# A change to a kernel

A Trainium2 kernel in raw Bass. Each change is traced through the code before it is run; then its result is given, and at the end why.

## The inputs

From the reference program:

~~~python
kernel_name = 'mk_cond_resid_d2_seqx_r2_2ab1ba'
_drawn_inputs = setup_inputs
def setup_inputs(seed: int=0):
    np.random.seed(seed)
    _w = jnp.asarray
    def _rec_inputs():
        import jax
        import jax.numpy as jnp
        _rk = jax.random.key(seed)
        x = -0.000125 + 0.9999 * jax.random.normal(jax.random.fold_in(_rk, 1), (16, 512, 512), jnp.float32)
        _lenS = 512 - jax.random.randint(jax.random.fold_in(_rk, 7), (16,), 0, max(1, 512 // 4) + 1, jnp.int32)
        _lenS2 = 512 - jax.random.randint(jax.random.fold_in(_rk, 8), (16,), 0, max(1, 512 // 4) + 1, jnp.int32)
        cond_512 = 0.00782532 + 1.00527 * jax.random.normal(jax.random.fold_in(_rk, 11), (16, 256), jnp.float32)
        return (x, cond_512)
    x, cond_512 = _rec_inputs()
    def _L0_cond_setup():
        import jax, jax.numpy as jnp
        import numpy as np
        IN_DIM = 512
        OUT_DIM = 512
        MU_DIM = 256
        K = 30
        key = jax.random.key(seed)
        k1, k2, k3, k4, k5 = jax.random.split(key, 5)
        B, S = (16, 1024)
        x = jax.random.normal(k1, (B, S, IN_DIM), dtype=jnp.float32)
        mu = jax.random.normal(k2, (B, MU_DIM), dtype=jnp.float32)
        W_dec = jax.random.normal(k3, (MU_DIM, (IN_DIM + 1) * K), dtype=jnp.float32) / np.sqrt(MU_DIM)
        b_dec = jax.random.normal(k4, ((IN_DIM + 1) * K,), dtype=jnp.float32) * 0.01
        V = jax.random.normal(k5, (K, OUT_DIM), dtype=jnp.float32) / np.sqrt(K)
        return {'x': x, 'mu': mu, 'W_dec': W_dec, 'b_dec': b_dec, 'V': V}
    _L0_cond_all = _L0_cond_setup()
    _L0_cond_in = {k: v for k, v in _L0_cond_all.items() if k in ('W_dec', 'b_dec', 'V')}
    del _L0_cond_all
    def _L1_cond_setup():
        import jax, jax.numpy as jnp
        import numpy as np
        W_DIM = 256
        CLAMP = 256.0
        key = jax.random.key(seed)
        ks = jax.random.split(key, 6)
        B, L, C = (8, 4096, 512)
        return {'x': jax.random.normal(ks[0], (B, L, C), dtype=jnp.float32), 'w': jax.random.normal(ks[1], (B, W_DIM), dtype=jnp.float32), 'weight': jax.random.normal(ks[2], (C, C), dtype=jnp.float32), 'bias': jax.random.normal(ks[3], (C,), dtype=jnp.float32), 'affine_w': jax.random.normal(ks[4], (C, W_DIM), dtype=jnp.float32), 'affine_b': jnp.ones((C,), dtype=jnp.float32)}
    _L1_cond_all = _L1_cond_setup()
    _L1_cond_in = {k: v for k, v in _L1_cond_all.items() if k in ('weight', 'bias', 'affine_w', 'affine_b')}
    del _L1_cond_all
    return {'x': x, 'cond_512': cond_512, 'L0_cond_W_dec': _L0_cond_in['W_dec'], 'L0_cond_b_dec': _L0_cond_in['b_dec'], 'L0_cond_V': _L0_cond_in['V'], 'L1_cond_weight': _L1_cond_in['weight'], 'L1_cond_bias': _L1_cond_in['bias'], 'L1_cond_affine_w': _L1_cond_in['affine_w'], 'L1_cond_affine_b': _L1_cond_in['affine_b']}
def setup_inputs(seed=0):
    import zlib
    import numpy as np
    out = dict(_drawn_inputs(seed))
    spreads = {'L1_cond_affine_b': (1.0, 0.2)}
    factors = {'L0_cond_b_dec': 5.667}
    for name, (base, spread) in spreads.items():
        noise = np.random.default_rng([zlib.crc32(name.encode()), seed]).standard_normal(out[name].shape)
        drawn = base * np.exp(spread * noise) if base else spread * noise
        out[name] = jnp.asarray(drawn.astype(out[name].dtype))
    for name, factor in factors.items():
        out[name] = (out[name] * factor).astype(out[name].dtype)
    return out
~~~

## The kernel

This version passes the check below. Parts that the changes do not touch are left out, as marked.

~~~python
from contextlib import ExitStack
import concourse.bass as bass
from concourse import mybir
fp32 = mybir.dt.float32
fp32r = mybir.dt.float32r
ALU = mybir.AluOpType
ACT = mybir.ActivationFunctionType
P = 128
def build(nc, x, cond, w_dec, b_dec, v_mat, weight, bias, affine_w, affine_b, out):
    B, S, C = x.shape
    MU = cond.shape[1]
    K = v_mat.shape[0]
    CT, TT, MT = C // P, S // P, MU // P
    GR = P // 4
# ... lines 15 to 18 left out
    CHUNKS = 8
    CHUNK = TILE_COLS // CHUNKS
    DEC_BUFS = 3
    BG = P // CT
    KB = 4
    U_BANKS = -(-K // KB)
    NT = TT
    ctx = ExitStack()
    with ctx:
# ... lines 28 to 31 left out
        def sem(name):
            return ctx.enter_context(nc.semaphore(name))
# ... lines 34 to 36 left out
        cond_t = sb("cond_t", [P, MT, BG])
        affb_col = sb("affb_col", [P, CT])
        dec = [sb(f"dec{n}", [P, MT, CT, CHUNK]) for n in range(DEC_BUFS)]
        u_rows = sb("u_rows", [P, TILE_COLS])
        dec_last = sb("dec_last", [P, MT, K])
        dec_last4 = sb("dec_last4", [P, MT, 4, GR])
# ... lines 43 to 47 left out
        v_stat = sb("v_stat", [P, C], fp32r)
        vt_hi = sb("vt_hi", [P, CT, P], fp32r)
        vt_lo = sb("vt_lo", [P, CT, P], fp32r)
        va_stat = sb("va_stat", [P, C], fp32r)
        w_hi = sb("w_hi", [P, CT, C], fp32r)
        w_lo = sb("w_lo", [P, CT, C], fp32r)
# ... lines 54 to 57 left out
        d_rows = sb("d_rows", [B, C])
        d_dram = nc.dram_tensor("d_dram", [B, C], fp32, kind="Internal").ap()
        d_all = [sb(f"d_all{n}", [P, C]) for n in range(2)]
        bias_all = sb("bias_all", [P, C])
        S0, U0, TAB = 0, CT, CT + 1
        tab_all = sb("tab_all", [P, B, TAB])
        tab = [sb(f"tab{n}", [P, TAB]) for n in range(2)]
        x_in = [sb(f"x_in{n}", [P, TT, C]) for n in range(2)]
        xt_hi = sb("xt_hi", [P, CT, S], fp32r)
        xt_lo = sb("xt_lo", [P, CT, S], fp32r)
        h_stack = sb("h_stack", [P, S], fp32r)
        xm_hi = [sb(f"xm_hi{n}", [P, CT, S], fp32r) for n in range(2)]
# ... lines 70 to 76 stand in the diff
        h_ps = pb("h_ps", [P, S])
        y_ps = [pb(f"y_ps{n}", [P, S]) for n in range(2)]
# ... lines 79 to 85 stand in the diff
        affb_loaded = sem("affb_loaded")
        bias_loaded = sem("bias_loaded")
        d_stored = sem("d_stored")
        d_loaded = [sem(f"d_loaded{n}") for n in range(2)]
# ... lines 90 to 96 stand in the diff
        ident_ready = sem("ident_ready")
        last_ready = sem("last_ready")
        setup_pe = sem("setup_pe")
        setup_act = sem("setup_act")
        setup_dve = sem("setup_dve")
        u_made = sem("u_made")
        u_in_rows = sem("u_in_rows")
        u_turned = sem("u_turned")
        u_kept = sem("u_kept")
        tab_ready = sem("tab_ready")
        u_hi_done = sem("u_hi_done")
        u_stat_ready = sem("u_stat_ready")
        xt_done = sem("xt_done")
        xt_hi_done = sem("xt_hi_done")
        xt_lo_done = sem("xt_lo_done")
        h_done = sem("h_done")
        h_hi_done = sem("h_hi_done")
        h_stacked = sem("h_stacked")
        x1_done = sem("x1_done")
        xm_hi_done = sem("xm_hi_done")
        xm_lo_done = sem("xm_lo_done")
        rank_done = sem("rank_done")
        x1_made = sem("x1_made")
        y_done = sem("y_done")
        y_scaled = sem("y_scaled")
        biased = sem("biased")
# ... lines 123 to 128 stand in the diff
        dec_v = w_dec.rearrange("(m p) n -> p m n", p=P)
# ... lines 130 to 136 stand in the diff
            for half in range(2):
                step(B // 2 - 1, half, seen=2, last=half == 1)
        @block.sync
        def _(eng):
            def load_dec(q):
                if q >= DEC_BUFS:
# ... lines 143 to 168 stand in the diff
                if not last:
                    eng.wait_ge(out_ready, NT * (b + 1))
                    eng.dma_start(out_v[b], x1[half][:, :, :]).then_inc(out_stored[half], 16)
                else:
                    for t in range(NT):
                        if t < NT - 1:
                            eng.wait_ge(out_ready, NT * b + t + 1)
                        else:
# ... lines 177 to 182 stand in the diff
        @block.scalar
        def _(eng):
            eng.dma_start(affb_rows[:, :], affine_b.rearrange("(t p) -> t p", p=P)).then_inc(affb_loaded, 16)
            eng.dma_start(dec_last[:, :, :], dec_v[:, :, C * K:(C + 1) * K]).then_inc(last_loaded, 16)
            eng.dma_start(bdec_col[:, :, :], b_dec[0:C * K].rearrange("(t p k) -> p t k", p=P, k=K))\
                .then_inc(bdec_loaded, 16)
            eng.wait_ge(zeroed, 2)
            for g in range(4):
                eng.dma_start(v_raw[g * GR:g * GR + K, :], v_mat).then_inc(v_loaded, 16)
            for g in range(3):
                eng.dma_start(bdec_last[g * GR:g * GR + K, :],
                              b_dec[C * K:(C + 1) * K].rearrange("(k a) -> k a", a=1)).then_inc(bdec_loaded, 16)
            eng.dma_start(bias_all[:, :], bias.partition_broadcast(P)).then_inc(bias_loaded, 16)
            eng.wait_ge(zeroed, 3)
            eng.wait_ge(setup_pe, 1)
            eng.activation(cond_t[:, :, 0:B], h_ps[:, 0:MT * B].rearrange("p (m b) -> p m b", m=MT),
                           ACT.Identity)
            eng.activation(affb_col[:, :], h_ps[:, MT * B:MT * B + CT], ACT.Identity)\
                .then_inc(setup_act, 1)
            for m in range(MT):
                eng.wait_ge(setup_pe, 2 + m)
                eng.activation(affine_t[:, m, :], y_ps[m][:, :], ACT.Identity).then_inc(setup_act, 1)
            for c in range(CT):
                eng.wait_ge(setup_pe, 5 + c)
                eng.activation(w_hi[:, c, :], xt_ps[:, c, :], ACT.Identity).then_inc(setup_act, 1)
# ... lines 208 to 223 stand in the diff
                for c in range(CT):
                    eng.wait_ge(x1_done, CT * (b - 1) + c + 1)
                    eng.activation(xm_hi[half][:, c, :], xt_ps[:, c, :], ACT.Identity,
                                   scale=tab[half][:, S0 + c:S0 + c + 1]).then_inc(xm_hi_done, 1)
            def prepare(turn, half):
                b = 2 * turn + half
                eng.activation(u_stat[half][:, :, 0:3, :],
                               u_all[:, b, :, :].unsqueeze(2).broadcast_to([P, CT, 3, GR]), ACT.Identity)\
                    .then_inc(u_hi_done, 1)
                eng.activation(tab[half][:, :], tab_all[:, b, :], ACT.Identity).then_inc(tab_ready, 1)
            def keep_rows(q):
                eng.wait_ge(u_made, q + 1)
                eng.activation(u_rows[:, q * CHUNK:(q + 1) * CHUNK], y_ps[q % 2][:, 0:CHUNK], ACT.Identity)\
                    .then_inc(u_in_rows, 1)
            split_xt(0, 0)
            for c in range(CT):
                eng.wait_ge(xt_lo_done, c + 1)
                eng.activation(xm_hi[0][:, c, :], xt_ps[:, c, :], ACT.Identity,
                               scale=tab_all[:, 0, S0 + c:S0 + c + 1]).then_inc(xm_hi_done, 1)
            eng.wait_ge(setup_dve, 7)
            eng.activation(inv[:, :], var[:, :], ACT.Sqrt).then_inc(setup_act, 1)
            keep_rows(0)
            eng.wait_ge(v_loaded, 16 * 4)
            eng.activation(v_stat[:, :], v_raw[:, :], ACT.Identity).then_inc(setup_act, 1)
            keep_rows(1)
            eng.wait_ge(setup_pe, 11)
            for c in range(CT):
                last = eng.activation(vt_hi[:, c, :], r_ps[:, c * P:(c + 1) * P], ACT.Identity,
# ... lines 252 to 268 stand in the diff
                if last:
                    return
                split_xt(*nxt)
                stack_h(*nxt)
# ... lines 273 to 278 stand in the diff
            eng.wait_ge(setup_act, 1)
            eng.wait_ge(setup_pe, 4)
            s_view = tab_all[:, :, S0:S0 + CT].rearrange("p b c -> p c b")
            eng.scalar_tensor_tensor(s_view, r_ps[:, 0:CT * B].rearrange("p (c b) -> p c b", c=CT), GAIN,
                                     affb_col[:, :].unsqueeze(2).broadcast_to([P, CT, B]),
                                     ALU.mult, ALU.add).then_inc(setup_dve, 1)
            eng.wait_ge(setup_dve, 1)
            eng.tensor_tensor(style_sq[:, :, :], s_view, s_view, ALU.mult).then_inc(setup_dve, 1)
            for c in range(CT):
# ... lines 288 to 305 stand in the diff
                for c in range(CT):
                    eng.wait_ge(xm_hi_done, CT * b + c + 1)
# ... lines 308 to 324 stand in the diff
                if t == 0:
                    eng.wait_ge(d_loaded[half], 16 * (turn + 1))
                if seen >= 1:
                    eng.wait_ge(out_ready, n - NT + 1)
                eng.wait_ge(y_done, n + 1)
                eng.tensor_tensor(y[:, t, :], bank or y_ps[t % 2][:, :], d_all[half][:, :], ALU.mult)\
                    .then_inc(y_scaled, 1)
            def clip(turn, half, t):
                eng.wait_ge(biased, NT * (2 * turn + half) + t + 1)
                eng.tensor_scalar(y[:, t, :], y[:, t, :], CLAMP, -CLAMP, ALU.min, ALU.max).then_inc(clipped, 1)
            split_xt(0, 0)
            for c in range(CT):
                eng.wait_ge(xm_hi_done, c + 1)
                eng.scalar_tensor_tensor(xm_lo[0][:, c, :], xt_ps[:, c, :], tab_all[:, 0, S0 + c:S0 + c + 1],
                                         xm_hi[0][:, c, :].bitcast(fp32), ALU.mult, ALU.subtract)\
                    .then_inc(xm_lo_done, 1)
            eng.wait_ge(setup_pe, 9)
            eng.tensor_scalar(var[:, :], r_ps[0:B, :], EPS, None, ALU.add).then_inc(setup_dve, 1)
            eng.wait_ge(setup_act, 12)
            eng.reciprocal(inv[:, :], inv[:, :]).then_inc(setup_dve, 1)
            eng.wait_ge(setup_dve, 8)
            eng.tensor_tensor(newton[:, :], inv[:, :], inv[:, :], ALU.mult).then_inc(setup_dve, 1)
            eng.wait_ge(setup_dve, 9)
            eng.tensor_tensor(newton[:, :], newton[:, :], var[:, :], ALU.mult).then_inc(setup_dve, 1)
            eng.wait_ge(setup_dve, 10)
            eng.tensor_scalar(newton[:, :], newton[:, :], -0.5, 1.5, ALU.mult, ALU.add)\
                .then_inc(setup_dve, 1)
            eng.wait_ge(setup_dve, 11)
            eng.tensor_tensor(d_rows[:, :], inv[:, :], newton[:, :], ALU.mult).then_inc(setup_dve, 1)
            eng.wait_ge(setup_pe, 10)
            eng.wait_ge(bdec_loaded, 16 * 4)
            eng.tensor_scalar(tab_all[:, :, U0:U0 + 1], h_ps[:, 0:B].unsqueeze(2), bdec_last[:, 0:1], None,
                              ALU.add).then_inc(setup_dve, 1)
            group1 = slice(GR, 2 * GR)
            eng.wait_ge(setup_act, 13)
            eng.tensor_tensor(v_stat[group1, :], v_raw[group1, :], v_stat[group1, :].bitcast(fp32),
                              ALU.subtract).then_inc(setup_dve, 1)
            eng.wait_ge(setup_act, 14)
            for c in range(CT):
                last = eng.scalar_tensor_tensor(vt_lo[:, c, :], r_ps[:, c * P:(c + 1) * P],
# ... lines 365 to 373 stand in the diff
                eng.wait_ge(u_turned, n + 1)
                eng.tensor_tensor(
                    u_all[:, :, :, k0:k0 + ranks].rearrange("p b t k -> p k t b"),
# ... lines 377 to 400 stand in the diff
                make_x1(turn, half, 3, seen)
                if seen >= 1:
                    clip(*prev, 3)
                scale_y(turn, half, 0, seen)
                if not last:
                    split_xt(*nxt)
                clip(turn, half, 0)
                scale_y(turn, half, 1, seen)
                if not last:
                    stack_h(*nxt)
                clip(turn, half, 1)
                scale_y(turn, half, 2, seen)
                if not last:
                    split_x1(*nxt)
                    make_x1(*nxt, 0, seen + 1)
                    make_x1(*nxt, 1, seen + 1)
                clip(turn, half, 2)
                scale_y(turn, half, 3, seen)
                if not (isinstance(turn, int) and turn == B // 2 - 1):
                    u_low(turn + 1, half)
                if last:
                    t, n = NT - 1, NT * B
                    eng.wait_ge(y_scaled, n)
                    eng.tensor_tensor(y[:, t, :], y[:, t, :], bias_all[:, :], ALU.add).then_inc(biased, 1)
                    clip(turn, half, t)
                    eng.wait_ge(clipped, n)
                    eng.tensor_tensor(x1[half][:, t, :], x1[half][:, t, :], y[:, t, :], ALU.add)\
                        .then_inc(last_out_ready, 1)
            run_steps(eng, step)
        @block.gpsimd
        def _(eng):
# ... lines 432 to 442 left out
            eng.tensor_copy(dec_last4[:, :, 0:3, 0:K],
                            dec_last[:, :, :].unsqueeze(2).broadcast_to([P, MT, 3, K])).then_inc(last_ready, 1)
            eng.wait_ge(bias_loaded, 16)
            def add_bias(turn, half, t):
                eng.wait_ge(y_scaled, NT * (2 * turn + half) + t + 1)
                eng.tensor_tensor(y[:, t, :], y[:, t, :], bias_all[:, :], ALU.add).then_inc(biased, 1)
            def finish(turn, half, t):
                b = 2 * turn + half
                eng.wait_ge(x1_made, NT * b + t + 1)
                eng.wait_ge(clipped, NT * b + t + 1)
# ... lines 453 to 465 stand in the diff
            eng.wait_ge(ident_ready, 2)
            eng.wait_ge(cond_loaded, 16)
            for m in range(MT):
                eng.transpose(h_ps[:, m * B:(m + 1) * B], cond_rows[:, m * P:(m + 1) * P], ident[0:B, 0:B])
            eng.wait_ge(affb_loaded, 16)
# ... lines 471 to 478 stand in the diff
                                          tile_position=(0, t * BG))
                last.then_inc(u_made, 1)
            eng.wait_ge(affine_loaded, 16)
            for m in range(MT):
                for c in range(CT):
                    last = eng.transpose(y_ps[m][:, c * P:(c + 1) * P], affine_rows[:, c, m * P:(m + 1) * P],
                                         ident[:, :])
                last.then_inc(setup_pe, 1)
            eng.wait_ge(setup_act, 3)
            for c in range(CT):
                for m in range(MT):
                    last = eng.matmul(r_ps[:, c * B:(c + 1) * B], affine_t[:, m, c * P:(c + 1) * P],
                                      cond_t[:, m, 0:B], start=m == 0, stop=m == MT - 1)
            last.then_inc(setup_pe, 1)
            eng.wait_ge(weight_loaded, 16)
            for c in range(CT):
                for o in range(CT):
# ... lines 496 to 536 stand in the diff
                    eng.wait_ge(y_scaled, n - 1)
                toks = slice(t * P, (t + 1) * P)
                bank = bank or y_ps[t % 2][:, :]
# ... lines 540 to 557 stand in the diff
            last.then_inc(setup_pe, 1)
            eng.wait_ge(last_ready, 2)
            for m in range(MT):
# ... lines 561 to 591 stand in the diff
                    eng.wait_ge(u_kept, n - 2)
                for k in range(k0, min(k0 + KB, K)):
# ... lines 594 to 618 stand in the diff
                if not last:
                    product_h(*nxt, seen + 1)
                main_tile(turn, half, 2, seen)
                if not last:
                    add_rank(*nxt)
                    rank_tile(*nxt, 0)
                    rank_tile(*nxt, 1)
                main_tile(turn, half, 3, seen)
            run_steps(eng, step)
# ... lines 628 to 645 left out
~~~

## The check

Each version is built for the chip and then run in the instruction-level simulator with its race detector on. The run must end, and the outputs must be finite and agree with the reference within bounds. A version can fail by a data race, a semaphore race, a deadlock, NaN or inf, wrong values, a read of memory that it has not written, or a refusal by the build. The simulator fills memory that was never written with NaN and refuses most reads of bytes that still belong to an earlier tile.

## Change 1, to the kernel above

~~~diff
--- before.py
+++ after.py
@@ -70,7 +70,11 @@
         xm_lo = [sb(f"xm_lo{n}", [P, CT, S], fp32r) for n in range(2)]
         x1 = [sb(f"x1_{n}", [P, TT, C]) for n in range(2)]
         y = sb("y", [P, NT, C])
-        weight_rows, w_sq = x1
+        weight_rows, w_sq = x_in[0], x1[1]
+        va_rows = x1[1][:, 0, :]
+        first_h = vt_hi[:, :, :].rearrange("p c k -> p (c k)")
+        first_x = x1[0]
+        early_hi, early_lo = xm_hi[1], xm_lo[1]
         affine_rows = y[:, 0:MT, :].rearrange("p a (t m) -> p (a t) m", m=MU)
         affine_t = y[:, MT:2 * MT, :]
         xt_ps = pb("xt_ps", [P, CT, S])
@@ -79,7 +83,6 @@
         r_ps = pb("r_ps", [P, C])
         turn_ps = (*y_ps, r_ps)
         rank_ps = (r_ps, h_ps)
-        first_rank_ps = (r_ps, *y_ps, r_ps)
         cond_loaded = sem("cond_loaded")
         affine_loaded = sem("affine_loaded")
         weight_loaded = sem("weight_loaded")
@@ -90,7 +93,7 @@
         bdec_loaded = sem("bdec_loaded")
         last_loaded = sem("last_loaded")
         v_loaded = sem("v_loaded")
-        dec_loaded = [sem(f"dec_loaded{n}") for n in range(DEC_BUFS)]
+        dec_loaded = [[sem(f"dec_loaded{n}_{m}") for m in range(MT)] for n in range(DEC_BUFS)]
         x_loaded = [sem(f"x_loaded{n}") for n in range(2)]
         out_stored = [sem(f"out_stored{n}") for n in range(2)]
         zeroed = sem("zeroed")
@@ -123,6 +126,8 @@
         clipped = sem("clipped")
         out_ready = sem("out_ready")
         last_out_ready = sem("last_out_ready")
+        first_y_done = sem("first_y_done")
+        first_y_added = sem("first_y_added")
         block = ctx.enter_context(nc.Block())
         x_v = x.rearrange("b (t p) c -> b p t c", p=P)
         out_v = out.rearrange("b (t p) c -> b p t c", p=P)
@@ -130,7 +135,6 @@
         dec_tiles = dec_v[:, :, 0:C * K].rearrange("p m (t n) -> p m t n", t=CT)
         TURNS = (1, B // 2 - 1)
         def run_steps(eng, step):
-            step(0, 1, seen=1)
             with eng.Fori(*TURNS) as turn:
                 for half in range(2):
                     step(turn, half, seen=2)
@@ -143,26 +147,31 @@
                     eng.wait_ge(u_made, q - DEC_BUFS + 1)
                 for m in range(MT):
                     eng.dma_start(dec[q % DEC_BUFS][:, m, :, :], dec_tiles[:, m, :, q * CHUNK:(q + 1) * CHUNK])\
-                        .then_inc(dec_loaded[q % DEC_BUFS], 16)
+                        .then_inc(dec_loaded[q % DEC_BUFS][m], 16)
             eng.dma_start(cond_rows[:, :], cond).then_inc(cond_loaded, 16)
             eng.dma_start(affine_rows, affine_w.rearrange("(t p) m -> p t m", p=P)).then_inc(affine_loaded, 16)
             eng.dma_start(weight_rows[:, :, :], weight.rearrange("(t p) c -> p t c", p=P))\
                 .then_inc(weight_loaded, 16)
-            eng.dma_start(x_in[0][:, :, :], x_v[0]).then_inc(x_loaded[0], 16)
-            for q in range(CHUNKS - 1):
+            eng.dma_start(first_x[:, :, :], x_v[0]).then_inc(x_loaded[0], 16)
+            for q in range(CHUNKS):
                 load_dec(q)
-            eng.wait_ge(setup_dve, 12)
-            eng.dma_start(d_dram, d_rows[:, :]).then_inc(d_stored, 16)
-            load_dec(CHUNKS - 1)
+                if q == CHUNKS // 2:
+                    eng.wait_ge(setup_dve, 12)
+                    eng.dma_start(d_dram, d_rows[:, :]).then_inc(d_stored, 16)
+                if q == CHUNKS // 2 + 1:
+                    eng.wait_ge(d_stored, 16)
+                    for half in range(2):
+                        eng.dma_start(d_all[half][:, :], d_dram[half].partition_broadcast(P))\
+                            .then_inc(d_loaded[half], 16)
             eng.dma_start(x_in[1][:, :, :], x_v[1]).then_inc(x_loaded[1], 16)
-            eng.wait_ge(d_stored, 16)
-            for half in range(2):
-                eng.dma_start(d_all[half][:, :], d_dram[half].partition_broadcast(P)).then_inc(d_loaded[half], 16)
+            eng.wait_ge(setup_pe, 4 + CT)
+            eng.dma_start(x_in[0][:, :, :], x_v[2]).then_inc(x_loaded[0], 16)
             def step(turn, half, seen, last=False):
                 b = 2 * turn + half
                 if not (isinstance(turn, int) and turn == B // 2 - 1):
-                    eng.wait_ge(x1_made, NT * (b + 1))
-                    eng.dma_start(x_in[half][:, :, :], x_v[b + 2]).then_inc(x_loaded[half], 16)
+                    if seen >= 1:
+                        eng.wait_ge(x1_made, NT * (b + 1))
+                        eng.dma_start(x_in[half][:, :, :], x_v[b + 2]).then_inc(x_loaded[half], 16)
                     eng.wait_ge(y_scaled, NT * (b + 1))
                     eng.dma_start(d_all[half][:, :], d_dram[b + 2].partition_broadcast(P))\
                         .then_inc(d_loaded[half], 16)
@@ -177,6 +186,7 @@
                             eng.wait_ge(last_out_ready, 1)
                         eng.dma_start(out_v[b][:, t, :], x1[half][:, t, :]).then_inc(out_stored[half], 16)
             step(0, 0, seen=0)
+            step(0, 1, seen=1)
             run_steps(eng, step)
             eng.wait_ge(out_stored[0], 16 * (B // 2))
             eng.wait_ge(out_stored[1], 16 * (B // 2 - 1 + NT))
@@ -208,16 +218,16 @@
             for c in range(CT):
                 eng.wait_ge(setup_dve, 3 + c)
                 eng.activation(w_sq[:, c, :], xt_ps[:, c, :], ACT.Square).then_inc(setup_act, 1)
-            def split_xt(turn, half):
-                b = 2 * turn + half
-                for c in range(CT):
+            def split_xt(turn, half, tiles=range(CT), hi=xt_hi):
+                b = 2 * turn + half
+                for c in tiles:
                     eng.wait_ge(xt_done, CT * b + c + 1)
-                    eng.activation(xt_hi[:, c, :], xt_ps[:, c, :], ACT.Identity).then_inc(xt_hi_done, 1)
-            def stack_h(turn, half):
-                b = 2 * turn + half
-                eng.wait_ge(tab_ready, b + 1)
-                eng.wait_ge(h_done, b + 1)
-                eng.activation(h_stack[:, :], h_ps[:, :], ACT.Identity, bias=tab[half][:, U0:U0 + 1])\
+                    eng.activation(hi[:, c, :], xt_ps[:, c, :], ACT.Identity).then_inc(xt_hi_done, 1)
+            def stack_h(turn, half, nth=None, stack=h_stack[:, :], bank=h_ps):
+                nth = 2 * turn + half if nth is None else nth
+                eng.wait_ge(tab_ready, nth + 1)
+                eng.wait_ge(h_done, nth + 1)
+                eng.activation(stack, bank[:, :], ACT.Identity, bias=tab[half][:, U0:U0 + 1])\
                     .then_inc(h_hi_done, 1)
             def split_x1(turn, half):
                 b = 2 * turn + half
@@ -252,17 +262,21 @@
                                       scale=tab_all[:, 0, S0 + c:S0 + c + 1])
             last.then_inc(setup_act, 1)
             keep_rows(2)
-            eng.wait_ge(setup_pe, 12)
-            eng.activation(va_stat[:, :], h_ps[:, :], ACT.Identity).then_inc(setup_act, 1)
-            for q in range(3, CHUNKS):
+            keep_rows(3)
+            keep_rows(4)
+            eng.wait_ge(setup_dve, 16)
+            eng.activation(va_stat[:, :], va_rows, ACT.Identity).then_inc(setup_act, 1)
+            for q in range(5, CHUNKS):
                 keep_rows(q)
+            split_xt(0, 1, range(3), early_hi)
             eng.wait_ge(u_kept, U_BANKS)
+            prepare(0, 1)
+            split_xt(0, 1, range(3, CT), early_hi)
             prepare(0, 0)
-            stack_h(0, 0)
-            prepare(0, 1)
-            split_xt(0, 1)
-            stack_h(0, 1)
+            stack_h(0, 1, 0)
+            stack_h(0, 0, 1, first_h, r_ps)
             split_x1(0, 1)
+            eng.wait_ge(h_stacked, 2)
             prepare(1, 0)
             def step(turn, half, seen, last=False):
                 nxt = (turn + half, 1 - half)
@@ -273,6 +287,7 @@
                 split_x1(*nxt)
                 if not (isinstance(turn, int) and turn == B // 2 - 1):
                     prepare(turn + 1, half)
+            step(0, 1, seen=1)
             run_steps(eng, step)
         @block.vector
         def _(eng):
@@ -288,18 +303,18 @@
                 eng.wait_ge(setup_act, 4 + c)
                 eng.tensor_tensor(w_lo[:, c, :], xt_ps[:, c, :], w_hi[:, c, :].bitcast(fp32),
                                   ALU.subtract).then_inc(setup_dve, 1)
-            def split_xt(turn, half):
-                b = 2 * turn + half
-                for c in range(CT):
+            def split_xt(turn, half, tiles=range(CT), hi=xt_hi, lo=xt_lo):
+                b = 2 * turn + half
+                for c in tiles:
                     eng.wait_ge(xt_hi_done, CT * b + c + 1)
-                    eng.tensor_tensor(xt_lo[:, c, :], xt_ps[:, c, :], xt_hi[:, c, :].bitcast(fp32),
+                    eng.tensor_tensor(lo[:, c, :], xt_ps[:, c, :], hi[:, c, :].bitcast(fp32),
                                       ALU.subtract).then_inc(xt_lo_done, 1)
-            def stack_h(turn, half):
-                b = 2 * turn + half
+            def stack_h(turn, half, nth=None, stack=h_stack, bank=h_ps):
+                nth = 2 * turn + half if nth is None else nth
                 lo = slice(2 * GR, 3 * GR)
-                eng.wait_ge(h_hi_done, b + 1)
-                eng.scalar_tensor_tensor(h_stack[lo, :], h_ps[lo, :], tab[half][lo, U0:U0 + 1],
-                                         h_stack[lo, :].bitcast(fp32), ALU.add, ALU.subtract)\
+                eng.wait_ge(h_hi_done, nth + 1)
+                eng.scalar_tensor_tensor(stack[lo, :], bank[lo, :], tab[half][lo, U0:U0 + 1],
+                                         stack[lo, :].bitcast(fp32), ALU.add, ALU.subtract)\
                     .then_inc(h_stacked, 1)
             def split_x1(turn, half):
                 b = 2 * turn + half
@@ -308,17 +323,18 @@
                     eng.scalar_tensor_tensor(xm_lo[half][:, c, :], xt_ps[:, c, :], tab[half][:, S0 + c:S0 + c + 1],
                                              xm_hi[half][:, c, :].bitcast(fp32), ALU.mult, ALU.subtract)\
                         .then_inc(xm_lo_done, 1)
-            def u_low(turn, half):
-                b = 2 * turn + half
-                eng.wait_ge(u_hi_done, b + 1)
+            def u_low(turn, half, nth=None):
+                b = 2 * turn + half
+                nth = b if nth is None else nth
+                eng.wait_ge(u_hi_done, nth + 1)
                 eng.tensor_tensor(u_stat[half][:, :, 3, :], u_all[:, b, :, :], u_stat[half][:, :, 0, :].bitcast(fp32),
                                   ALU.subtract).then_inc(u_stat_ready, 1)
-            def make_x1(turn, half, t, seen, bank=None):
+            def make_x1(turn, half, t, seen, source=None):
                 b = 2 * turn + half
                 if t == 0 and seen >= 2:
                     eng.wait_ge(out_stored[half], 16 * turn)
                 eng.wait_ge(rank_done, NT * b + t + 1)
-                eng.tensor_tensor(x1[half][:, t, :], bank or rank_ps[t % 2][:, :], x_in[half][:, t, :], ALU.add)\
+                eng.tensor_tensor(x1[half][:, t, :], rank_ps[t % 2][:, :], (source or x_in[half])[:, t, :], ALU.add)\
                     .then_inc(x1_made, 1)
             def scale_y(turn, half, t, seen, bank=None):
                 n = NT * (2 * turn + half) + t
@@ -365,9 +381,15 @@
                                                 tab_all[:, 0, S0 + c:S0 + c + 1], vt_hi[:, c, :].bitcast(fp32),
                                                 ALU.mult, ALU.subtract)
             last.then_inc(setup_dve, 1)
+            for t in range(2):
+                scale_y(0, 0, t, 0, xt_ps[:, t, :])
+            eng.wait_ge(setup_pe, 12)
+            eng.tensor_tensor(va_rows, h_ps[:, :], d_all[0][:, :], ALU.mult).then_inc(setup_dve, 1)
+            scale_y(0, 0, 2, 0, xt_ps[:, 2, :])
             eng.wait_ge(setup_act, 15)
-            eng.tensor_tensor(va_stat[group1, :], h_ps[group1, :], va_stat[group1, :].bitcast(fp32),
+            eng.tensor_tensor(va_stat[group1, :], va_rows[group1, :], va_stat[group1, :].bitcast(fp32),
                               ALU.subtract).then_inc(setup_dve, 1)
+            scale_y(0, 0, 3, 0, xt_ps[:, 3, :])
             eng.wait_ge(zeroed, 4)
             for n, k0 in enumerate(range(0, K, KB)):
                 ranks = min(KB, K - k0)
@@ -377,24 +399,48 @@
                     turn_ps[n % 3][:, 0:ranks * P].rearrange("p (k t b) -> p k t b", k=ranks, t=CT)[:, :, :, 0:B],
                     bdec_col[:, :, k0:k0 + ranks].rearrange("p t k -> p k t").unsqueeze(3)
                     .broadcast_to([P, ranks, CT, B]), ALU.add).then_inc(u_kept, 1)
-            u_low(0, 0)
-            stack_h(0, 0)
+                if n in (2, 4):
+                    split_xt(0, 1, range(n // 2 - 1, n // 2), early_hi, early_lo)
+            split_xt(0, 1, range(2, 3), early_hi, early_lo)
+            u_low(0, 1, 0)
+            split_xt(0, 1, range(3, CT), early_hi, early_lo)
+            u_low(0, 0, 1)
+            stack_h(0, 1, 0)
+            stack_h(0, 0, 1, first_h, r_ps)
+            split_x1(0, 1)
+            def add_first(t):
+                eng.wait_ge(biased, t + 1)
+                eng.wait_ge(first_y_done, t + 1)
+                eng.tensor_tensor(y[:, t, :], y[:, t, :], xt_ps[:, t, :], ALU.add).then_inc(first_y_added, 1)
+            def clip_first(t):
+                eng.wait_ge(first_y_added, t + 1)
+                clip(0, 0, t)
+            make_x1(0, 0, 0, 0, first_x)
+            make_x1(0, 0, 1, 0, first_x)
             for t in range(NT):
-                scale_y(0, 0, t, 0, xt_ps[:, t, :])
-            u_low(0, 1)
-            make_x1(0, 0, 0, 0, first_rank_ps[0][:, :])
-            split_xt(0, 1)
-            make_x1(0, 0, 1, 0, first_rank_ps[1][:, :])
-            clip(0, 0, 0)
-            stack_h(0, 1)
-            make_x1(0, 0, 2, 0, first_rank_ps[2][:, :])
-            make_x1(0, 0, 3, 0, first_rank_ps[3][:, :])
-            clip(0, 0, 1)
-            split_x1(0, 1)
+                add_first(t)
+            for t in range(NT):
+                clip_first(t)
+            u_low(1, 0)
+            make_x1(0, 0, 2, 0, first_x)
+            scale_y(0, 1, 0, 1)
+            make_x1(0, 0, 3, 0, first_x)
             make_x1(0, 1, 0, 1)
+            clip(0, 1, 0)
             make_x1(0, 1, 1, 1)
-            clip(0, 0, 2)
-            u_low(1, 0)
+            scale_y(0, 1, 1, 1)
+            split_xt(1, 0)
+            make_x1(0, 1, 2, 1)
+            make_x1(0, 1, 3, 1)
+            scale_y(0, 1, 2, 1)
+            clip(0, 1, 1)
+            stack_h(1, 0)
+            clip(0, 1, 2)
+            split_x1(1, 0)
+            make_x1(1, 0, 0, 2)
+            make_x1(1, 0, 1, 2)
+            scale_y(0, 1, 3, 1)
+            u_low(1, 1)
             def step(turn, half, seen, last=False):
                 nxt, prev = (turn + half, 1 - half), (turn + half - 1, 1 - half)
                 make_x1(turn, half, 2, seen)
@@ -453,13 +499,17 @@
                 eng.tensor_tensor(x1[half][:, t, :], x1[half][:, t, :], y[:, t, :], ALU.add).then_inc(out_ready, 1)
             def step(turn, half, seen, last=False):
                 add_bias(turn, half, 0)
-                if seen >= 1:
+                if seen >= 2:
                     finish(turn + half - 1, 1 - half, 3)
                 for t in range(1, NT):
                     if not (last and t == NT - 1):
                         add_bias(turn, half, t)
                     finish(turn, half, t - 1)
-            step(0, 0, seen=0)
+            for t in range(NT):
+                add_bias(0, 0, t)
+            for t in range(NT):
+                finish(0, 0, t)
+            step(0, 1, seen=1)
             run_steps(eng, step)
         @block.tensor
         def _(eng):
@@ -471,8 +521,8 @@
             eng.transpose(h_ps[:, MT * B:MT * B + CT], affb_rows[:, :], ident[0:CT, 0:CT])\
                 .then_inc(setup_pe, 1)
             def make_u(q):
-                eng.wait_ge(dec_loaded[q % DEC_BUFS], 16 * MT * (q // DEC_BUFS + 1))
                 for m in range(MT):
+                    eng.wait_ge(dec_loaded[q % DEC_BUFS][m], 16 * (q // DEC_BUFS + 1))
                     for t in range(CT):
                         last = eng.matmul(y_ps[q % 2][t * BG:(t + 1) * BG, 0:CHUNK], cond_t[:, m, :],
                                           dec[q % DEC_BUFS][:, m, t, :], start=m == 0, stop=m == MT - 1,
@@ -496,41 +546,42 @@
                     last = eng.transpose(xt_ps[:, c, o * P:(o + 1) * P], weight_rows[:, o, c * P:(c + 1) * P],
                                          ident[:, :])
                 last.then_inc(setup_pe, 1)
-            def transpose_x(turn, half, first=False):
+            def transpose_x(turn, half, source=None, tiles=range(CT), first_y=False):
                 eng.wait_ge(x_loaded[half], 16 * (turn + 1))
-                for c in range(CT):
-                    if first:
-                        eng.wait_ge(y_scaled, c + 1)
+                for c in tiles:
+                    if first_y:
+                        eng.wait_ge(first_y_added, c + 1)
                     for t in range(TT):
-                        last = eng.matmul(xt_ps[:, c, t * P:(t + 1) * P], x_in[half][:, t, c * P:(c + 1) * P],
+                        last = eng.matmul(xt_ps[:, c, t * P:(t + 1) * P],
+                                          (source or x_in[half])[:, t, c * P:(c + 1) * P],
                                           ident[:, :], is_transpose=True, start=t == 0, stop=False,
                                           skip_group_check=True)
                     last.then_inc(xt_done, 1)
-            def product_h(turn, half, seen):
-                b = 2 * turn + half
-                eng.wait_ge(u_stat_ready, b + 1)
+            def product_h(turn, half, seen, nth=None, parts=(xt_hi, xt_lo), bank=h_ps):
+                b = 2 * turn + half
+                eng.wait_ge(u_stat_ready, (b if nth is None else nth) + 1)
                 if seen >= 1:
                     eng.wait_ge(x1_made, NT * b)
                 for c in range(CT):
                     u_c = u_stat[half][:, c, :, :].rearrange("p g k -> p (g k)")
-                    for part, x_part, parted in ((0, xt_hi, xt_hi_done), (1, xt_lo, xt_lo_done)):
+                    for part, parted in enumerate((xt_hi_done, xt_lo_done)):
                         eng.wait_ge(parted, CT * b + c + 1)
-                        last = eng.matmul(h_ps[:, :], u_c, x_part[:, c, :], start=c == 0 and part == 0,
+                        last = eng.matmul(bank[:, :], u_c, parts[part][:, c, :], start=c == 0 and part == 0,
                                           stop=c == CT - 1 and part == 1)
                 last.then_inc(h_done, 1)
-            def add_rank(turn, half):
-                b = 2 * turn + half
-                eng.wait_ge(h_stacked, b + 1)
+            def add_rank(turn, half, nth=None):
+                b = 2 * turn + half
+                eng.wait_ge(h_stacked, (b if nth is None else nth) + 1)
                 for c in range(CT):
                     eng.matmul(xt_ps[:, c, :], v_stat[:, c * P:(c + 1) * P], h_stack[:, :], start=False,
                                stop=True, skip_group_check=True).then_inc(x1_done, 1)
-            def rank_tile(turn, half, t, bank=None):
-                b = 2 * turn + half
-                if t >= 2 and bank is None:
-                    eng.wait_ge(x1_made, NT * b + t - 1)
-                eng.matmul(bank or rank_ps[t % 2][:, :], h_stack[:, t * P:(t + 1) * P], v_stat[:, :], start=True, stop=True)\
+            def rank_tile(turn, half, t, stack=h_stack[:, :], free=None):
+                b = 2 * turn + half
+                if t >= 2 or free:
+                    eng.wait_ge(x1_made, free or NT * b + t - 1)
+                eng.matmul(rank_ps[t % 2][:, :], stack[:, t * P:(t + 1) * P], v_stat[:, :], start=True, stop=True)\
                     .then_inc(rank_done, 1)
-            def main_tile(turn, half, t, seen, bank=None, more_follows=False):
+            def main_tile(turn, half, t, seen, between=None, bank=None):
                 b = 2 * turn + half
                 n = NT * b + t
                 if seen >= 1:
@@ -540,18 +591,18 @@
                 for c in range(CT):
                     if t == 0:
                         eng.wait_ge(xm_lo_done, CT * b + c + 1)
-                    eng.matmul(bank, xm_hi[half][:, c, toks], w_hi[:, c, :], start=c == 0, stop=False,
-                               skip_group_check=more_follows)
-                    eng.matmul(bank, xm_hi[half][:, c, toks], w_lo[:, c, :], start=False, stop=False,
-                               skip_group_check=more_follows)
+                    eng.matmul(bank, xm_hi[half][:, c, toks], w_hi[:, c, :], start=c == 0, stop=False)
+                    eng.matmul(bank, xm_hi[half][:, c, toks], w_lo[:, c, :], start=False, stop=False)
                     last = eng.matmul(bank, xm_lo[half][:, c, toks], w_hi[:, c, :], start=False,
-                                      stop=c == CT - 1 and not more_follows, skip_group_check=more_follows)
-                    if seen >= 1 and t == 0 and c >= 2:
-                        rank_tile(turn, half, c)
-                if not more_follows:
-                    last.then_inc(y_done, 1)
+                                      stop=c == CT - 1)
+                    if between and c < CT - 1:
+                        between(c)
+                last.then_inc(y_done, 1)
+                if between:
+                    between(CT - 1)
+            make_u(0)
             eng.wait_ge(setup_act, 11)
-            transpose_x(0, 0)
+            transpose_x(0, 0, first_x)
             eng.wait_ge(setup_dve, 2)
             for c in range(CT):
                 last = eng.matmul(r_ps[0:B, :], style_sq[:, c, :], w_sq[:, c, :], start=c == 0, stop=c == CT - 1)
@@ -561,31 +612,35 @@
                 last = eng.matmul(h_ps[:, 0:B], dec_last4[:, m, :, :].rearrange("p g k -> p (g k)"),
                                   cond_t[:, m, 0:B], start=m == 0, stop=m == MT - 1)
             last.then_inc(setup_pe, 1)
-            make_u(0)
+            make_u(1)
             eng.wait_ge(xm_lo_done, CT)
-            main_tile(0, 0, 0, 0, xt_ps[:, 0, :], more_follows=True)
-            make_u(1)
-            main_tile(0, 0, 1, 0, xt_ps[:, 1, :], more_follows=True)
+            main_tile(0, 0, 0, 0, bank=xt_ps[:, 0, :])
+            eng.wait_ge(u_in_rows, 1)
+            make_u(2)
             eng.wait_ge(v_loaded, 16 * 4)
             eng.wait_ge(setup_dve, 7)
             for c in range(CT):
                 last = eng.transpose(r_ps[:, c * P:(c + 1) * P], v_raw[:, c * P:(c + 1) * P], ident[:, :])
             last.then_inc(setup_pe, 1)
-            eng.wait_ge(u_in_rows, 1)
-            make_u(2)
-            main_tile(0, 0, 2, 0, xt_ps[:, 2, :], more_follows=True)
+            main_tile(0, 0, 1, 0, bank=xt_ps[:, 1, :])
+            eng.wait_ge(u_in_rows, 2)
+            make_u(3)
+            main_tile(0, 0, 2, 0, bank=xt_ps[:, 2, :])
+            eng.wait_ge(u_in_rows, 3)
+            make_u(4)
             eng.wait_ge(setup_dve, 15)
             for c in range(CT):
                 eng.matmul(h_ps[:, :], vt_hi[:, c, :], w_hi[:, c, :], start=c == 0, stop=False)
                 eng.matmul(h_ps[:, :], vt_hi[:, c, :], w_lo[:, c, :], start=False, stop=False)
                 last = eng.matmul(h_ps[:, :], vt_lo[:, c, :], w_hi[:, c, :], start=False, stop=c == CT - 1)
             last.then_inc(setup_pe, 1)
-            eng.wait_ge(u_in_rows, 2)
-            make_u(3)
-            main_tile(0, 0, 3, 0, xt_ps[:, 3, :], more_follows=True)
-            for q in range(4, CHUNKS):
+            for q in range(5, CHUNKS):
                 eng.wait_ge(u_in_rows, q - 1)
                 make_u(q)
+                if q == 5:
+                    main_tile(0, 0, 3, 0, bank=xt_ps[:, 3, :])
+            eng.wait_ge(y_scaled, NT)
+            transpose_x(0, 1, tiles=range(2))
             eng.wait_ge(u_in_rows, CHUNKS)
             for n, k0 in enumerate(range(0, K, KB)):
                 if n >= 3:
@@ -594,25 +649,35 @@
                     last = eng.transpose(turn_ps[n % 3][:, (k - k0) * P:(k - k0 + 1) * P],
                                          u_rows[:, k:k + (P - 1) * K + 1:K], ident[:, :])
                 last.then_inc(u_turned, 1)
-            eng.wait_ge(setup_dve, 16)
-            product_h(0, 0, 0)
-            eng.wait_ge(h_stacked, 1)
+            transpose_x(0, 1, tiles=range(2, CT))
+            product_h(0, 1, 0, 0, (early_hi, early_lo))
+            eng.wait_ge(u_kept, U_BANKS)
+            product_h(0, 0, 0, 1)
+            add_rank(0, 1, 0)
+            def first_ranks(c):
+                if c == 2:
+                    eng.wait_ge(h_stacked, 2)
+                if c >= 2:
+                    rank_tile(0, 0, c - 2, first_h)
+            def more_first_ranks(c):
+                if c < 2:
+                    rank_tile(0, 0, c + 2, first_h)
+            main_tile(0, 1, 0, 1, between=first_ranks)
             for t in range(NT):
-                eng.matmul(xt_ps[:, t, :], h_stack[:, t * P:(t + 1) * P], va_stat[:, :], start=False, stop=True,
-                           skip_group_check=True).then_inc(y_done, 1)
-            for t in range(3):
-                rank_tile(0, 0, t, first_rank_ps[t][:, :])
-            transpose_x(0, 1, first=True)
-            eng.wait_ge(x1_made, 1)
-            rank_tile(0, 0, 3, first_rank_ps[3][:, :])
-            product_h(0, 1, 0)
-            add_rank(0, 1)
-            eng.wait_ge(x1_made, NT)
-            rank_tile(0, 1, 0)
-            rank_tile(0, 1, 1)
+                eng.matmul(xt_ps[:, t, :], first_h[:, t * P:(t + 1) * P], va_stat[:, :], start=True, stop=True)\
+                    .then_inc(first_y_done, 1)
+            main_tile(0, 1, 1, 1, between=more_first_ranks)
+            transpose_x(1, 0, first_y=True)
+            main_tile(0, 1, 2, 1, between=lambda c: rank_tile(0, 1, c, free=NT + c - 1))
+            main_tile(0, 1, 3, 1)
+            product_h(1, 0, 2)
+            add_rank(1, 0)
+            rank_tile(1, 0, 0)
+            rank_tile(1, 0, 1)
             def step(turn, half, seen, last=False):
                 nxt = (turn + half, 1 - half)
-                main_tile(turn, half, 0, seen)
+                main_tile(turn, half, 0, seen,
+                          between=lambda c: rank_tile(turn, half, c) if c >= 2 else None)
                 if not last:
                     transpose_x(*nxt)
                 main_tile(turn, half, 1, seen)
~~~

### Trace

1. The diff, hunk by hunk.
 - Aliases: `weight_rows` moves from x1[0] to x_in[0]; `va_rows` = x1[1][:,0,:]; `first_h` = vt_hi; `first_x` = x1[0]; `early_hi/lo` = xm_hi[1]/xm_lo[1].
 - Semaphores: `dec_loaded` becomes one per buffer and m; `first_y_done` and `first_y_added` are new.
 - Sync: x_v[0] goes to x1[0], all dec loads run in one loop, x_v[2] goes to x_in[0] after setup_pe 8.
 - Scalar: va_stat is read from va_rows; the head handles half 1 first.
 - Vector: y of step (0,0) is scaled by d before the rank part is added.
 - Gpsimd: biases first, then finishes.
 - Tensor: reordered head, with `between` callbacks.

2. The moved weight. `weight_rows` is x_in[0], read by the tensor transposes that give setup_pe 5 to 8. The reload is `eng.wait_ge(setup_pe, 4 + CT)` with CT=4, so 8. The setup_pe count: 1 cond/affb, 2 and 3 affine, 4 style, 5..8 weight. This agrees with `eng.wait_ge(setup_pe, 5 + c)`. Closed. x_loaded[0] reaches 16 for x_v[0] and 32 for x_v[2]. Both may be in flight together: the wait for 16 in transpose_x(0,0) could be met by a mix unless the first is done before the second is issued. Before the x_v[2] issue, the sync queue waits only on setup_dve 12, d_stored, u_made and setup_pe 8. Does setup_dve 12 imply x_loaded[0] at 16? setup_dve counts: 1 style, 2 style_sq, 3..6 w_lo, 7 var; var needs setup_pe 9, which follows transpose_x(0,0) on the tensor queue. So the first load has landed and the 16 wait has passed. Closed.

3. dec loads. Does `dec_loaded[n][m]` hold two loads in flight? load_dec(q) for q>=3 waits u_made q-2, after make_u(q-3), which waited on both m. Closed. dec buffer reads are finished by u_made, incremented by the last matmul of make_u.

4. Deadlock in sync: at q=4 setup_dve 12 is needed, having issued load_dec(4), which waits u_made 2. setup_dve 12 is d_rows, needing setup_act 12 (Sqrt), setup_pe 9. Tensor: make_u(0), transpose_x, style sum (9), last (10), make_u(1). Scalar does Sqrt after setup_dve 7, before keep_rows(0). No dec beyond 1 is needed. At q=5 d_stored follows. load_dec(5) needs u_made 3, that is make_u(2), which needs u_in_rows 1. Fine.

5. make_u(0) now stands before `eng.wait_ge(setup_act, 11)`. It writes y_ps[0], which affine used; scalar evacuated affine_t m=0 at setup_act 2, and the tensor already waited setup_act 3. Closed. setup_act: 1, 2-3, 4-7 w_hi, 8-11 w_sq, 12 sqrt, 13 v_stat, 14 vt_hi, 15 va_stat. make_u(1) writes y_ps[1], same. make_u(2) waits u_in_rows 1, make_u(3) 2, make_u(4) 3; loop q=5 waits 4. All match "keep_rows(q-2) done".

6. x1[0] as first_x is loaded at the start without a wait; weight_rows no longer uses it. w_sq is x1[1], unchanged. va_rows overwrites w_sq c=0: its reader, the style sum, ended at setup_pe 9, and vector waits setup_pe 12. Closed.

7. main_tile(0,0,t) into xt_ps bank t with start=True: does it overwrite a bank still being read? Its inputs wait `xm_lo_done, CT`; xm_lo is vector's last read of x^T banks, and xm_hi (scalar) precedes it. Closed. y_done increments 1..4. scale_y(0,0,t) reads xt_ps t after y_done t+1, multiplies by d_all[0] after d_loaded[0] 16. In the vector queue, scale_y(0,0,0) and (0,0,1) follow vt_lo (setup_dve 15; 13 tab U0, 14 v_stat low). d_loaded[0] is loaded on sync at q=5. That needs u_made 3, which tensor gives with no need of setup_dve beyond: between make_u(1) and make_u(2) only xm_lo_done CT and u_in_rows 1. Fine.

8. Does anything sit between scale and va? vector: scale 0, 1 needs y_done 2: main_tile(0,0,1) after the v_raw transpose, no wait on vector past 7. Then `setup_pe, 12` : the va product needs setup_dve 15, make_u(4), hence u_in_rows 3, load_dec(4) (u_made 2). Scalar: keep 0, v_stat, keep 1, setup_pe 11, vt_hi (14), keep 2, 3, 4, then setup_dve 16. Tensor make_u(4) waits u_in_rows 3: fine. keep_rows(4) waits u_made 5: fine. Vector va_rows gives 16. Scale tile 2: y_done 3. `setup_act, 15`: va_stat by scalar after 16. Then setup_dve 17, subtract for group1. The read of va_rows on the same engine needs a wait: setup_act 15 follows from setup_dve 16. Good. scale tile 3: main_tile(0,0,3) after make_u(5), load_dec(5) at u_made 3. keep 3 for u_in_rows 4. Good.

9. Tensor's matmul with h_ps: va product writes h_ps after the earlier h_ps reader tab_all U0 (setup_dve 13). Good.

10. `eng.wait_ge(y_scaled, NT)` then transpose_x(0,1, tiles 0,1): writes xt_ps 0,1 after vector has read all four. x_loaded[1] waits 16 for x_in[1], sent after the loop of q<8. load_dec(7) needs u_made 5. Fine. xt_done 5, 6. make_u(6), (7) need u_in_rows 5 and 6; keep_rows(5..7) on scalar come after va_stat, which needs 16 on vector. Fine.

11. u_turned banks: turn_ps = y_ps0, y_ps1, r_ps after u_in_rows 8. r_ps last read: vt_hi and vt_lo at setup_dve 15. Good. Vector loop of n=0..7 (U_BANKS = 8): splits at n=2 gives range(0,1), n=4 range(1,2). vector needs xt_hi_done 5, 6 from scalar split_xt(0,1,range(3)) : scalar does c=0,1 then waits xt_done 7 for c=2, which tensor gives after all the turns. Tensor turns wait u_kept n-2, vector continues after c=0,1. No cycle. Then vector split c=2 after loop needs xt_hi_done 7; xt_done 7 from tensor transposes after the last turn. Scalar then waits u_kept 8: done. prepare(0,1): u_hi_done 1, tab_ready 1. split c=3, then prepare(0,0): u_hi_done 2, tab_ready 2. Vector u_low(0,1,0) waits u_hi_done 1, gives u_stat_ready 1; u_low(0,0,1) waits 2. Matching.

12. early_hi/lo = xm_hi[1], xm_lo[1], used for x^T of half 1, then split_x1(0,1) overwrites them. product_h(0,1,0,0,(early...)) reads parts. split_x1 waits x1_done CT*(b-1)+c+1 = c+1, from add_rank(0,1,0), which on tensor follows product_h, and matmuls complete in program order by the Trainium skill's tensor engine page. Vector's read of early_hi in its split finishes before h products, by xt_lo_done. Closed.

13. product_h(0,1): waits u_stat_ready 1, seen=0, xt_hi_done 5..8, xt_lo_done 5..8, writes h_ps. Prior h_ps reader: vector's group1 subtract now reads va_rows, and its va_rows product read h_ps, giving setup_dve 16. Tensor's later waits: u_stat_ready 1 comes after on vector. The removed `setup_dve, 16` wait for va_stat group1 (now 17) is covered by y_scaled 4? scale tile 3 is behind subtract on the vector; completion in FIFO order, and u_kept, u_stat_ready are far later. DVE queue is strict FIFO. va_stat read comes after waits on those. Closed.

14. product_h(0,0,0,seen=1,nth missing): `product_h(0, 0, 0, 1)` has parameters (turn, half, seen, nth), so seen=0, nth=1. bank default h_ps, parts xt_hi/xt_lo. Yet the stack calls read `stack_h(0, 0, 1, first_h, r_ps)`: bank r_ps for half 0. Question: does product_h(0,0) write r_ps? The signature is `product_h(turn, half, seen, nth=None, parts=(xt_hi, xt_lo), bank=h_ps)`, and the call passes no bank. The matmul `eng.matmul(bank[:, :], u_c, ...)` with `start=c == 0 and part == 0` goes to h_ps, immediately after product_h(0,1) wrote it. The preceding `eng.wait_ge(u_kept, U_BANKS)` frees r_ps (turn bank of n=2, 5), which fits a write to r_ps, but no line gives the bank.

15. What follows. Tensor runs product_h(0,1) into h_ps, h_done 1; then waits u_stat_ready 2 and overwrites h_ps. Scalar's `stack_h(0, 1, 0)` waits tab_ready 1 and h_done 1 and reads h_ps; vector reads h_ps[64:96] after h_hi_done 1. Nothing makes the second product wait for these: its waits are u_kept 8, u_stat_ready 2, and xt_*_done 1..4, all met early. Scalar's read after h_done 1 lies beside tensor's start=True write: same bank, unordered. u_stat_ready 2 comes from vector's u_low(0,0,1), ahead of stack_h(0,1,0) on that queue, so it orders nothing after the read.

16. r_ps for the first item would hold the last turned ranks, n=5, finite, so first_h would also be wrong. The race stands ahead of it, on every schedule unordered.

17. Remaining places briefly. scalar's `stack_h(0, 0, 1, first_h, r_ps)` writes vt_hi after va matmuls (setup_pe 12): covered. `wait_ge(h_stacked, 2)` before prepare(1,0) orders tab[0]. x1[0] as first_x with make_x1 in place elementwise: same tile read and written. first_y_done precedes add_first, with the xt_ps banks free after add_rank split by xm_lo_done CT*1+4 in main_tile(0,1,0). gpsimd finish waits x1_made and clipped. No earlier failure shows.

18. Forecast: the second first-step product lands in h_ps while scalar and vector still read the first, with no ordering wait. A race detector reports this before the wrong values reach an output, so a data race is expected first, with wrong values behind it.

Verdict before the run: it fails with a data race (chance of passing: 4 in 100).

### Result

The version failed with a data race.

~~~text
PsumBankConflict: PSUM bank conflict (core 0): Activation READ(h_ps) and the earlier PE WRITE(h_ps) both use PSUM bank 4, partitions 0-31, and nothing orders them: the earlier instruction is PE instruction #242 and engine Activation is only synchronized with PE instructions through #239.
Prior Instruction I-1379 :  PE Matmult wait:S[xt_hi_done]>=2 out=[dt.float32@h_ps_set:[[512, 128], [1, 512]]] in=[dt.float32r@xt_hi_set+512:[[2048, 128], [1, 512]], dt.float32r@u_stat0_set+128:[[512, 128], [1, 128]]] start_tensor_calc=False stop_tensor_calc=False tile_size=(128, 128) tile_position=(0, 0) 
Current Instruction I-258 : ACT Activation wait:S[h_done]>=1 out=[dt.float32r@h_stack_set:[[512, 128], [1, 512]]] in=[dt.float32@h_ps_set:[[512, 128], [1, 512]], dt.float32@tab1_set+4:[[5, 128], [1, 1]], 1, 0] func=ActivationFunctionType.Identity  update:S[h_hi_done]++1
~~~

## Trying a fix

Steps 14 and 15 found this fault. The message's later Activation reads h_ps for stack_h(0, 1, 0) after h_done 1; PE #242, waiting xt_hi_done 2, is the c=1 matmul of product_h(0, 0, 0, 1). That call must name r_ps, which its stack_h calls read.

~~~diff
--- before.py
+++ after.py
@@ -653,5 +653,5 @@
             product_h(0, 1, 0, 0, (early_hi, early_lo))
             eng.wait_ge(u_kept, U_BANKS)
-            product_h(0, 0, 0, 1)
+            product_h(0, 0, 0, 1, bank=r_ps)
             add_rank(0, 1, 0)
             def first_ranks(c):
~~~

The wait for u_kept 8 frees r_ps before the product, h_ps keeps item 1 until both stack reads end, and the h_stacked 2 wait guards the first rank tile's overwrite of r_ps. No semaphore count or space changes. The remaining risk is a second fault in the reordered head, such as first_h in vt_hi or the folded va_rows, or in a left-out line; the printed counts agree. Chance of passing: 88 in 100.

The patched version passed the check.

The run confirms that with `bank=r_ps` both head products pass the whole check, so no second fault shows there; it was not run on a chip. The patch cures the fault and adds no wait: the product now lands in the bank that its `stack_h` calls read. It gives up no overlap or part of the change. The other printed `product_h` calls mean `h_ps`, so none needs mending. The change's other hunks were not tested alone.

## Why change 1 failed

The rule that decides the case is that two engines may not use one PSUM bank over the same partitions with nothing ordering them. It comes from the message and from the Trainium skill's PSUM page. That page says the chip raises `PSUM_COLLISION` when the accesses meet in time, and that colliding reads return wrong data, so the kernel can also go wrong on a chip.

Before the change, `eng.wait_ge(h_stacked, 1)` on the tensor queue stood between the two products.

The trace in hindsight. The forecast was right. Steps 14 and 15 decided it: the call without a bank, then the missing wait before the overwrite. The opening words of step 14, "seen=1,nth missing", misread the call, and the same step corrects them to seen=0, nth=1. The wrong values of step 16, with `first_h` built from an `r_ps` that still holds turned ranks of n=5, were not reached by the failing run; the patched version does not have that fault, because the product lands where it is read. The vector read of `h_ps` in step 15 was unordered too, though the message reports the Activation read, and the same edit separates both.

To carry over. When a change gives two back-to-back products separate banks, check that each producing call names the bank its consumer reads, and that something orders the readers before any reuse of either bank by another engine.
